# A change to a kernel

A Trainium2 kernel in raw Bass. Each change is traced through the code before it is run; then its result is given, and at the end why.

## The inputs

From the reference program:

~~~python
kernel_name = 'mk_prb_d1_jaxref_r8_3a9162'
~~~

The reference program's inputs, by name, type and shape:

~~~text
L0_attn_x: float32 [8, 512, 128]
L0_attn_norm_w: float32 [128]
L0_attn_in_proj_w: float32 [512, 128]
L0_attn_conv_w: float32 [256, 1, 4]
L0_attn_conv_b: float32 [256]
L0_attn_x_proj_w: float32 [40, 256]
L0_attn_dt_proj_w: float32 [256, 8]
L0_attn_dt_proj_b: float32 [256]
L0_attn_A_log: float32 [256, 16]
L0_attn_D_param: float32 [256]
L0_attn_out_proj_w: float32 [128, 256]
L0_ffn_w_router: float32 [8, 128]
L0_ffn_w_gate: float32 [8, 128, 352]
L0_ffn_w_up: float32 [8, 128, 352]
L0_ffn_w_down: float32 [8, 352, 128]
~~~

## The kernel

This version passes the check below. Parts that the changes do not touch are left out, as marked.

~~~python
import numpy as np
import concourse.bass as bass
from concourse import mybir
from contextlib import ExitStack
FP32 = mybir.dt.float32
ALU = mybir.AluOpType
# ... lines 7 to 13 stand in the diff
    NT = NB * TT
    NH = 2
    C = NH * P
    S = 16
# ... lines 18 to 27 stand in the diff
            return ctx.enter_context(nc.sbuf_tensor(name, shape, dt))
        def sem(name):
            return ctx.enter_context(nc.semaphore(name))
# ... lines 31 to 38 stand in the diff
        xp_sb = sb("xp_sb", [P, NH, R + 2 * S])
        dtw_sb = sb("dtw_sb", [R, C])
        dtb_sb = sb("dtb_sb", [P, NH])
        a_sb = sb("a_sb", [P, NH, S])
        d_sb = sb("d_sb", [P, NH])
        wo_sb = sb("wo_sb", [P, NH, H])
        wr_sb = sb("wr_sb", [P, E])
        wg_sb = sb("wg_sb", [P, E, F])
        wu_sb = sb("wu_sb", [P, E, F])
        wd_sb = sb("wd_sb", [P, E, 3, H])
        x_sb = sb("x_sb", [P, NT, H])
        stat = sb("stat", [P, NT, 6])
        tmp = [sb(f"tmp{i}", [P, NT]) for i in range(4)]
# ... lines 52 to 62 stand in the diff
        key = sb("key", [P, NT, E])
        m1 = sb("m1", [P, NT])
        m2 = sb("m2", [P, NT])
# ... lines 66 to 75 stand in the diff
        duT = [sb(f"duT{i}", [P, TT, C]) for i in range(2)]
# ... lines 77 to 99 stand in the diff
        def wait(eng, name, val):
# ... lines 101 to 120 stand in the diff
        def _(act):
# ... lines 122 to 128 stand in the diff
            act.wait_ge(s["st"], ST_LN)
            nc.scalar.activation(tmp[1][:, :], tmp[0][:, :], ACT.Sqrt).then_inc(s["rms_rt"], 1)
            act.wait_ge(s["st"], ST_RMS)
            nc.scalar.activation(tmp[1][:, :], tmp[0][:, :], ACT.Sqrt).then_inc(s["rms_rt"], 1)
            act.wait_ge(s["st"], ST_NORM)
            def rescale(b):
                act.wait_ge(s["xn_w"], b * TT + TT)
                wait(act, "xh_pe", b)
                for t in range(TT):
                    nc.scalar.activation(xh_st[:, t, :], xn_st[:, t, :], ACT.Copy,
# ... lines 139 to 145 stand in the diff
            rescale(0)
            with act.Fori(1, NB) as b:
# ... lines 148 to 226 stand in the diff
            nc.gpsimd.tensor_scalar(a_sb[:, :, :], a_sb[:, :, :], -1.0, 1.0, ALU.mult, ALU.mult).then_inc(s["w_scaled"], 1)
            nc.gpsimd.tensor_scalar(wz_sb[:, :], win_sb[:, C:2 * C], nw_sb[:, 0:1], 1.0, ALU.mult, ALU.mult).then_inc(s["w_scaled"], 1)
            nc.gpsimd.tensor_scalar(wk_sb[:, 0, :], win_sb[:, 0:C], nw_sb[:, 0:1], 1.0, ALU.mult, ALU.mult).then_inc(s["w_scaled"], 1)
            pool.wait_ge(s["w_scaled"], 3)
            for k in range(K - 1, -1, -1):
                nc.gpsimd.tensor_tensor(wk_sb[:, k, :], wk_sb[:, 0, :], cw_sb[:, k, :], ALU.mult).then_inc(s["w_scaled"], 1)
            with pool.Fori(0, NB) as b:
# ... lines 234 to 249 stand in the diff
                    front(b + 1, 1 - q, k)
            def gate(b, q):
                for hf in range(NH):
                    pool.wait_ge(s["g_sum"], 2 * b + hf + 1)
                    if hf == 0:
# ... lines 255 to 292 stand in the diff
            cnt = [0]
            def st(ins):
                cnt[0] += 1
                ins.then_inc(s["st"], 1)
                dve.wait_ge(s["st"], cnt[0])
# ... lines 298 to 321 left out
            st(nc.vector.tensor_tensor(a[:, :], a[:, :], var[:, :], ALU.mult))
            st(nc.vector.tensor_scalar(v1[:, :], a[:, :], RMS_EPS, None, ALU.add))
            assert cnt[0] == ST_RMS
            inverse_root(rms, 2)
# ... lines 326 to 338 stand in the diff
            dve.wait_ge(s["lgmm"], NT)
            bcast = lambda v: v[:, :].unsqueeze(2).to_broadcast([P, NT, E])
            ranks = rank_sb[:, :].unsqueeze(1).to_broadcast([P, NT, E])
            dve.wait_ge(s["in_small"], SMALL)
            st(nc.vector.tensor_copy(lg[:, :, :].rearrange("p n e -> p (n e)"), bank[2][:, 0:NT * E]))
            for m, oh in ((m1, oh1), (m2, oh2)):
                st(nc.vector.tensor_reduce(m[:, :], lg[:, :, :], AX.X, ALU.max))
                st(nc.vector.tensor_tensor(key[:, :, :], lg[:, :, :], bcast(m), ALU.is_equal))
                st(nc.vector.tensor_tensor(key[:, :, :], key[:, :, :], ranks, ALU.mult))
                st(nc.vector.tensor_reduce(kk[:, :], key[:, :, :], AX.X, ALU.max))
                st(nc.vector.tensor_tensor(oh[:, :, :], bcast(kk), ranks, ALU.is_equal))
                if m is m1:
# ... lines 351 to 384 stand in the diff
                    dve.wait_ge(s["da_rdy"], 2 * n + hf + 1)
                    dve.wait_ge(s["dbu_rdy"], 2 * n + hf + 1)
                    if hf == 0:
                        wait(dve, "ht_rdy", 2 * (n - 1))
# ... lines 389 to 405 left out
            def skip(b, q):
                wait(dve, "o_mm", b)
                for hf in range(NH):
                    dve.wait_ge(s["yb_mm"], 2 * b + hf + 1)
                    nc.vector.scalar_tensor_tensor(g_sb[:, hf, :], u_sb[q][:, hf, :], d_sb[:, hf:hf + 1], FB[hf][:, :],
                                                   ALU.mult, ALU.add).then_inc(s["g_sum"], 1)
            def store(b):
                dve.wait_ge(s["o_mm"], b + 1)
# ... lines 414 to 420 stand in the diff
                if k > 0:
# ... lines 422 to 440 stand in the diff
        def _(pe):
            MM = nc.tensor.matmul
            pe.wait_ge(s["in_small"], SMALL)
            def turn(b):
                for t in range(TT):
                    pe.wait_ge(s["xn_w"], b * TT + t + 1)
                    if t == 0:
                        wait(pe, "xnT_a", b)
                    last = nc.tensor.transpose(bank[0][:, t * P:(t + 1) * P], xn_st[:, t, :], id_sb[:, :])
                last.then_inc(s["xn_pe"], 1)
                for t in range(TT):
# ... lines 452 to 454 left out
                    last = nc.tensor.transpose(bank[1][:, t * P:(t + 1) * P], xh_st[:, t, :], id_sb[:, :])
                last.then_inc(s["xh_pe"], 1)
                pe.wait_ge(s["xnT_a"], b + 1)
                for t in range(TT):
                    MM(bank[2][:, bass.ds((b * TT + t) * E, E)], xnT_st[:, t * P:(t + 1) * P], wr_sb[:, :],
                       start=True, stop=True).then_inc(s["lgmm"], 1)
# ... lines 461 to 490 stand in the diff
                        last = nc.tensor.transpose(DBU[hf][:, t * P:(t + 1) * P], dbuT[k % 2][:, t, hf * P:(hf + 1) * P], id_sb[:, :])
                    last.then_inc(s["dbu_rdy"], 1)
            def h_turn(b, k):
                n = b * S + k
                pe.wait_ge(s["h_rdy"], 2 * n + 2)
                for i in range(2):
                    wait(pe, "y_acc", TT * (n - 1) + 2 * i + 2)
                    for t in (2 * i, 2 * i + 1):
                        for hf in range(NH):
# ... lines 500 to 539 stand in the diff
                    else:
                        wait(pe, "o_rdy", b - 1)
                    for t in (2 * i, 2 * i + 1):
                        for hf in range(NH):
                            last = nc.tensor.transpose(FB[1 - i][:, (t % 2) * C + hf * P:(t % 2) * C + (hf + 1) * P],
                                                       du[:, hf, t * P:(t + 1) * P], id_sb[:, :])
                    last.then_inc(s["dut_mm"], 1)
            def y_turn(b):
# ... lines 548 to 550 left out
                for hf in range(NH):
                    for t in range(TT):
                        last = nc.tensor.transpose(FB[hf][:, t * P:(t + 1) * P], y_sb[:, t, hf * P:(hf + 1) * P], id_sb[:, :])
                    last.then_inc(s["yb_mm"], 1)
            def project(b):
                pe.wait_ge(s["g_rdy"], 2 * b + 2)
                if not isinstance(b, int) or b < NB - 1:
                    pe.wait_ge(s["g_sum"], 2 * b + 2)
                for t in range(TT):
                    for hf in range(NH):
# ... lines 561 to 599 stand in the diff
    import concourse.bacc as bacc
    from concourse.bass_utils import run_bass_kernel_spmd
    def halves(a):
        a = np.asarray(a)
        return a.reshape(2, 128, -1).transpose(1, 0, 2)
    arrays = {
# ... lines 606 to 615 left out
        "w_out": halves(np.asarray(L0_attn_out_proj_w).T),
        "w_router": np.asarray(L0_ffn_w_router).T,
        "w_gate": np.asarray(L0_ffn_w_gate),
        "w_up": np.asarray(L0_ffn_w_up),
# ... lines 620 to 625 stand in the diff
    for name in _IN:
        a = np.ascontiguousarray(arrays[name])
# ... lines 628 to 633 stand in the diff
~~~

## The check

Each version is built for the chip and then run in the instruction-level simulator with its race detector on. The run must end, and the outputs must be finite and agree with the reference within bounds. A version can fail by a data race, a semaphore race, a deadlock, NaN or inf, wrong values, a read of memory that it has not written, or a refusal by the build. The simulator fills memory that was never written with NaN and refuses most reads of bytes that still belong to an earlier tile.

## Change 1, to the kernel above

~~~diff
--- before.py
+++ after.py
@@ -7,7 +7,7 @@
 ACT = mybir.ActivationFunctionType
 AX = mybir.AxisListType
 def build(nc, x, norm_w, w_in, conv_w, conv_b, x_proj, dt_proj, dt_b, a_log, d_par, w_out,
-          w_router, w_gate, w_up, w_down, ident, rank8, out):
+          w_router, w_gate, w_up, w_down, ident, rank8, before, steps, x_slots, y_slots, out):
     P = 128
     NB, T, H = 8, 512, 128
     TT = T // P
@@ -18,10 +18,14 @@
     K = conv_w.shape[0]
     R = dt_proj.shape[0]
     E, F = w_gate.shape[0], w_gate.shape[2]
-    FC = [(0, 128), (128, 128), (256, F - 256)]
+    FC = [(f, min(128, F - f)) for f in range(0, F, 128)]
+    NJ = 72
+    assert NJ * P >= 2 * NT * P + E * (P - 1) and x_slots.shape[0] == NJ * P
+    MB = NJ // (NB - 2)
+    NG = 4
     LN_EPS = 1e-5
     RMS_EPS = float(np.finfo(np.float32).eps)
-    ST_LN, ST_RMS, ST_NORM, ST_TOP = 7, 15, 20, 33
+    ST_LN, ST_RMS, ST_NORM, ST_TOP, ST_SEL, ST_SLOT, ST_TILE = 7, 15, 20, 33, 34, 55, 59
     ctx = ExitStack()
     with ctx:
         def sb(name, shape, dt=FP32):
@@ -31,8 +35,6 @@
         id_sb = sb("id_sb", [P, P])
         rank_sb = sb("rank_sb", [P, E])
         nw_sb = sb("nw_sb", [P, 1])
-        win_sb = sb("win_sb", [P, NH * C])
-        cw_sb = sb("cw_sb", [P, K, C])
         wk_sb = sb("wk_sb", [P, K, C])
         wz_sb = sb("wz_sb", [P, C])
         cb_sb = sb("cb_sb", [P, NH])
@@ -52,11 +54,12 @@
         mean = sb("mean", [P, NT])
         rstd = sb("rstd", [P, NT])
         rms = sb("rms", [P, NT])
-        xn_st = sb("xn_st", [P, TT, H])
-        xh_st = sb("xh_st", [P, TT, H])
-        xnT = sb("xnT", [P, NB * T])
+        xn_all = sb("xn_all", [P, NT, H])
+        before_sb = sb("before_sb", [P, P])
+        ones_sb = sb("ones_sb", [P, P])
+        steps_sb = sb("steps_sb", [P, NT + NJ])
+        zero_sb = sb("zero_sb", [P, NT])
         xhT = sb("xhT", [P, NB, T + K - 1])
-        xnT_st = sb("xnT_st", [P, T])
         lg = sb("lg", [P, NT, E])
         oh1 = sb("oh1", [P, NT, E])
         oh2 = sb("oh2", [P, NT, E])
@@ -66,10 +69,26 @@
         kk = sb("kk", [P, NT])
         p1 = sb("p1", [P, NT])
         p2 = sb("p2", [P, NT])
-        gates = sb("gates", [P, NT, E])
+        sel = sb("sel", [P, NT, E])
+        rank = sb("rank", [P, NT, E])
+        tot = sb("tot", [P, NT, E])
+        incl = sb("incl", [P, NT, E])
+        tiles = sb("tiles", [P, E])
+        ends = sb("ends", [P, E])
+        base = sb("base", [P, E])
+        slot = sb("slot", [P, 2, NT], mybir.dt.int32)
+        tkey = sb("tkey", [1, NJ, E])
+        tsum = sb("tsum", [1, NJ])
+        texp = sb("texp", [1, NJ], mybir.dt.int32)
         acc = x_sb
-        sg = sb("sg", [P, 3, T])
-        hT = sb("hT", [P, 3, T])
+        xs = [sb(f"xs{i}", [P, H]) for i in range(2)]
+        xT = sb("xT", [P, P])
+        th = sb("th", [P, F])
+        ga = sb("ga", [P, F])
+        hid = sb("hid", [P, F])
+        hidT = sb("hidT", [P, len(FC), P])
+        ys = [sb(f"ys{i}", [P, H]) for i in range(2)]
+        yg = sb("yg", [P, NG, 2, H])
         u_sb = [sb(f"u_sb{i}", [P, NH, T]) for i in range(2)]
         zs_sb = [sb(f"zs_sb{i}", [P, NH, T]) for i in range(2)]
         delta = [sb(f"delta{i}", [P, NH, T]) for i in range(2)]
@@ -77,23 +96,29 @@
         bc_sb = [sb(f"bc_sb{i}", [P, TT, 2 * S]) for i in range(2)]
         dtr_sb = sb("dtr_sb", [R, T])
         sp_m = sb("sp_m", [P, NH, T])
-        sp_a = sb("sp_a", [P, NH, T])
         sp_y = sb("sp_y", [P, NH, T])
         sp_l = sb("sp_l", [P, NH, T])
         sp_d = sb("sp_d", [P, NH, T])
         du = sb("du", [P, NH, T])
         dbuT = [sb(f"dbuT{i}", [P, TT, C]) for i in range(2)]
-        parts = [xnT[:, i * NH * T:(i + 1) * NH * T].rearrange("p (a c) -> p a c", a=NH) for i in range(4)]
-        da, h_sb = parts[0:2], parts[2:4]
+        da = [sb(f"da{i}", [P, NH, T]) for i in range(2)]
+        h_sb = [sb(f"h_sb{i}", [P, NH, T]) for i in range(2)]
         y_sb = sb("y_sb", [P, TT, C])
         g_sb = sb("g_sb", [P, NH, T])
+        xn_st = h_sb[1][:, 0, :].rearrange("p (t h) -> p t h", h=H)
+        xh_st = h_sb[1][:, 1, :].rearrange("p (t h) -> p t h", h=H)
+        win_sb = sp_l[:, 0, :]
+        xnT_st = sp_l[:, 1, :]
+        cw_sb = y_sb[:, :, :]
+        assert NH * C == T and K == TT
         bank = [ctx.enter_context(nc.psum_tensor(f"bank{i}", [P, 512], FP32)) for i in range(8)]
         DBU = bank[0:2]
         HT = [bank[2 + q][:, :].rearrange("p (a c) -> p a c", a=2) for q in range(2)]
         FB = bank[4:6]
-        names = """in_small in_taps in_x in_moe w_scaled a_ready stats_bn st rms_rt xn_w xh_w xn_pe xnT_a xnT_c xh_pe xhT_c
-                   lgmm lg_c rt exp_rt rt_p x_pad acc_w g_mm u_mm sg_rdy ht_w y_mm ep_acc gates_rdy
-                   dbuT_rdy dbu_rdy da_rdy h_rdy ht_rdy y_acc
+        GB, UB = bank[6], bank[7]
+        names = """in_small in_taps in_x in_moe fill w_scaled ones xn_c rk_mm scat xs_in0 xs_in1 xt_mm xt_rdy th_rdy ga_rdy hid_rdy hq_mm hq_rdy dn_mm ys_rdy ys_out0 ys_out1 gat0 gat1 gat2 gat3 comb dbuT_a g_init sp_corr a_ready stats_bn st rms_rt xn_w xh_w xn_pe xnT_a xnT_c xh_pe xhT_c
+                   lgmm lg_c rt exp_rt rt_p x_pad acc_w g_mm u_mm
+                   dbuT_p dbu_rdy da_rdy h_rdy ht_rdy y_acc
                    xc_mm u_rdy dtr_mm dtr_rdy v_mm v_out bc_mm bc_rdy z_mm z_rdy sp_exp sp_ln
                    sp_pool delta_rdy du_rdy dut_mm dut_rdy yb_mm g_sum g_rdy o_mm o_rdy o_out pool_go""".split()
         s = {k: sem(k) for k in names}
@@ -101,20 +126,51 @@
             if isinstance(val, int) and val <= 0:
                 return
             eng.wait_ge(s[name], val)
+        MOE = [k for k in range(S) if k % 4 != 3]
+        assert len(MOE) == MB and MB % 2 == 0
+        def tile_of(b, k):
+            return (b - 1) * MB + sum(m < k for m in MOE)
+        def par_of(k):
+            return sum(m < k for m in MOE) % 2
+        def half_of(b, k):
+            return (b - 1) * (MB // 2) + sum(m < k for m in MOE) // 2
         block = ctx.enter_context(nc.Block())
         x_v = x.rearrange("(n p) h -> p n h", p=P)
         out_v = out.rearrange("(n p) h -> p n h", p=P)
-        SMALL = 16 * 12
+        SMALL = 16 * 14
+        zblk = g_sb[:, 0, 0:P]
         @block.sync
         def _(sp):
             for b in range(NB):
                 sp.dma_start(x_sb[:, b * TT:(b + 1) * TT, :], x_v[:, b * TT:(b + 1) * TT, :]).then_inc(s["in_x"], 16)
+            sp.wait_ge(s["ones"], 3)
+            sp.dma_start(x_slots.rearrange("(p a) h -> p (a h)", p=P).rearrange("p (r c) -> p r c", c=P),
+                         zblk[:, :].unsqueeze(1).to_broadcast([P, NJ, P])).then_inc(s["fill"], 16)
             sp.dma_start(wg_sb[:, :, :], w_gate.rearrange("e h f -> h e f")).then_inc(s["in_moe"], 16)
             sp.dma_start(wu_sb[:, :, :], w_up.rearrange("e h f -> h e f")).then_inc(s["in_moe"], 16)
             for c, (f0, fn) in enumerate(FC):
                 sp.dma_start(wd_sb[0:fn, :, c, :], w_down[:, f0:f0 + fn, :].rearrange("e f h -> f e h")).then_inc(s["in_moe"], 16)
+            def load(j, q):
+                wait(sp, "xt_mm", j - 1)
+                sp.dma_start(xs[q][:, :], x_slots[bass.ds(j * P, P), :]).then_inc(s[f"xs_in{q}"], 16)
+            def store(j, q):
+                sp.wait_ge(s["ys_rdy"], j + 1)
+                sp.dma_start(y_slots[bass.ds(j * P, P), :], ys[q][:, :]).then_inc(s[f"ys_out{q}"], 16)
+            sp.wait_ge(s["scat"], 16 * 2 * NT)
+            load(0, 0)
+            load(1, 1)
+            store(0, 0)
+            with sp.Fori(1, NJ // 2) as i:
+                load(2 * i, 0)
+                store(2 * i - 1, 1)
+                load(2 * i + 1, 1)
+                store(2 * i, 0)
+            store(NJ - 1, 1)
             for b in range(NB):
-                sp.wait_ge(s["o_rdy"], b + 1)
+                if b < NB - 1:
+                    sp.wait_ge(s["comb"], 2 * TT * (b + 1))
+                else:
+                    sp.wait_ge(s["o_rdy"], NB)
                 sp.dma_start(out_v[:, b * TT:(b + 1) * TT, :], acc[:, b * TT:(b + 1) * TT, :]).then_inc(s["o_out"], 16)
             sp.wait_ge(s["o_out"], 16 * NB)
         @block.scalar
@@ -122,7 +178,7 @@
             for dst, src in ((id_sb[:, :], ident), (rank_sb[:, :], rank8), (nw_sb[:, :], norm_w), (win_sb[:, :], w_in),
                              (cb_sb[:, :], conv_b), (dtb_sb[:, :], dt_b), (d_sb[:, :], d_par), (dtw_sb[:, :], dt_proj),
                              (wr_sb[:, :], w_router), (xp_sb[:, :, :], x_proj), (wo_sb[:, :, :], w_out),
-                             (a_sb[:, :, :], a_log)):
+                             (a_sb[:, :, :], a_log), (before_sb[:, :], before), (steps_sb[:, :], steps)):
                 act.dma_start(dst, src).then_inc(s["in_small"], 16)
             act.wait_ge(s["in_small"], SMALL)
             nc.scalar.activation(a_sb[:, :, :], a_sb[:, :, :], ACT.Exp).then_inc(s["a_ready"], 1)
@@ -139,7 +195,6 @@
                                          scale=rms[:, bass.ds(b * TT + t, 1)]).then_inc(s["xh_w"], 1)
                 act.wait_ge(s["xn_pe"], b + 1)
                 wait(act, "lgmm", TT * b)
-                act.wait_ge(s["xnT_c"], b + 1)
                 nc.scalar.activation(xnT_st[:, :], bank[0][:, :], ACT.Copy).then_inc(s["xnT_a"], 1)
                 act.wait_ge(s["xh_pe"], b + 1)
                 nc.scalar.activation(xhT[:, bass.ds(b, 1), K - 1:], bank[1][:, :], ACT.Copy).then_inc(s["xhT_c"], 1)
@@ -148,79 +203,103 @@
                 rescale(b)
             act.wait_ge(s["st"], ST_TOP)
             nc.scalar.activation(p2[:, :], kk[:, :], ACT.Exp).then_inc(s["exp_rt"], 1)
-            def gate_silu(b):
-                for e in range(E):
-                    for c, (f0, fn) in enumerate(FC):
-                        m = b * E + e
-                        act.wait_ge(s["g_mm"], m * 3 + c + 1)
-                        wait(act, "ht_w", 3 * (m - 1) + c + 1)
-                        nc.scalar.activation(sg[0:fn, c, :], bank[c][0:fn, :], ACT.Silu).then_inc(s["sg_rdy"], 1)
-            gate_silu(0)
-            with act.Fori(1, NB) as b:
-                gate_silu(b)
-            def step(b, q, k, more):
+            def step(b, q, k, more, moe, edge):
                 n = b * S + k
+                if edge:
+                    wait(act, "dbu_rdy", 2 * (n - 1))
+                    if k == 0:
+                        act.wait_ge(s["dut_rdy"], 2 * b + 2)
+                    for t in range(TT):
+                        last = nc.scalar.activation(dbuT[k % 2][:, t, :], duT[q][:, t, :], ACT.Copy,
+                                                    scale=bc_sb[q][:, t, k:k + 1])
+                    last.then_inc(s["dbuT_a"], 1)
                 for hf in range(NH):
                     wait(act, "h_rdy", 2 * (n - 2) + hf + 1)
                     if k == 0 and hf == 0:
                         act.wait_ge(s["delta_rdy"], b + 1)
                     nc.scalar.activation(da[k % 2][:, hf, :], delta[q][:, hf, :], ACT.Exp,
                                          scale=a_sb[:, hf, k:k + 1]).then_inc(s["da_rdy"], 1)
+                if moe:
+                    experts(b, k)
                 if more:
                     front(b + 1, 1 - q, k)
+            def experts(b, k):
+                j, here, prev = tile_of(b, k), k in MOE, k - 1 in MOE
+                if prev:
+                    act.wait_ge(s["hq_mm"], j)
+                    wait(act, "dn_mm", j - 1)
+                    nc.scalar.activation(hidT[:, :, :].rearrange("p c t -> p (c t)"), GB[:, 0:len(FC) * P],
+                                         ACT.Copy).then_inc(s["hq_rdy"], 1)
+                if here:
+                    act.wait_ge(s["xt_mm"], j + 1)
+                    wait(act, "u_mm", j)
+                    nc.scalar.activation(xT[:, :], UB[:, 0:P], ACT.Copy).then_inc(s["xt_rdy"], 1)
+                if prev:
+                    q = 1 - par_of(k) if here else par_of(k - 1)
+                    act.wait_ge(s["dn_mm"], j)
+                    wait(act, f"ys_out{q}", 16 * half_of(b, k - 1))
+                    nc.scalar.activation(ys[q][:, :], UB[:, 0:H], ACT.Copy).then_inc(s["ys_rdy"], 1)
+                if here:
+                    act.wait_ge(s["g_mm"], j + 1)
+                    wait(act, "ga_rdy", j)
+                    nc.scalar.activation(th[:, :], GB[:, 0:F], ACT.Tanh, scale=0.5).then_inc(s["th_rdy"], 1)
             def front(b, q, k):
-                if k == 4:
+                if k == 5:
                     wait(act, "g_sum", 2 * (b - 1))
                     wait(act, "du_rdy", b - 1)
                     for hf in range(NH):
                         act.wait_ge(s["xc_mm"], 2 * b + hf + 1)
                         nc.scalar.activation(u_sb[q][:, hf, :], FB[hf][:, :], ACT.Silu,
                                              bias=cb_sb[:, hf:hf + 1]).then_inc(s["u_rdy"], 1)
+                if k == 6:
                     act.wait_ge(s["dtr_mm"], b + 1)
                     nc.scalar.activation(dtr_sb[:, :], FB[0][0:R, :], ACT.Copy).then_inc(s["dtr_rdy"], 1)
-                if k == 6:
-                    wait(act, "delta_rdy", b)
-                    for hf in range(NH):
-                        act.wait_ge(s["v_mm"], 2 * b + hf + 1)
-                        nc.scalar.activation(sp_m[:, hf, :], FB[1 - hf][:, :], ACT.Relu, bias=dtb_sb[:, hf:hf + 1])
-                        nc.scalar.activation(sp_a[:, hf, :], FB[1 - hf][:, :], ACT.Abs,
-                                             bias=dtb_sb[:, hf:hf + 1]).then_inc(s["v_out"], 1)
-                    act.wait_ge(s["v_out"], 2 * b + 2)
-                    nc.scalar.activation(sp_y[:, :, :], sp_a[:, :, :], ACT.Exp, scale=-1.0).then_inc(s["sp_exp"], 1)
-                    act.wait_ge(s["sp_pool"], 4 * b + 1)
-                    nc.scalar.activation(sp_l[:, :, :], sp_d[:, :, :], ACT.Ln).then_inc(s["sp_ln"], 1)
-                if k == 7:
+                if k in (7, 8):
+                    hf = k - 7
+                    if hf == 0:
+                        wait(act, "delta_rdy", b)
+                    act.wait_ge(s["v_mm"], 2 * b + hf + 1)
+                    nc.scalar.activation(sp_m[:, hf, :], FB[1 - hf][:, :], ACT.Relu, bias=dtb_sb[:, hf:hf + 1])
+                    nc.scalar.activation(sp_y[:, hf, :], FB[1 - hf][:, :], ACT.Abs,
+                                         bias=dtb_sb[:, hf:hf + 1]).then_inc(s["v_out"], 1)
+                    act.wait_ge(s["v_out"], 2 * b + hf + 1)
+                    nc.scalar.activation(sp_y[:, hf, :], sp_y[:, hf, :], ACT.Exp, scale=-1.0).then_inc(s["sp_exp"], 1)
+                if k == 9:
                     act.wait_ge(s["bc_mm"], b + 1)
                     nc.scalar.activation(bc_sb[q][:, :, :], FB[1][:, 0:TT * 2 * S].rearrange("p (t c) -> p t c", t=TT),
                                          ACT.Copy).then_inc(s["bc_rdy"], 1)
-                if k == 9:
+                    act.wait_ge(s["sp_pool"], 2 * b + 1)
+                    nc.scalar.activation(sp_l[:, :, :], sp_d[:, :, :], ACT.Ln).then_inc(s["sp_ln"], 1)
+                if k == 11:
                     wait(act, "g_rdy", 2 * (b - 1))
                     for hf in range(NH):
                         act.wait_ge(s["z_mm"], 2 * b + hf + 1)
                         nc.scalar.activation(zs_sb[q][:, hf, :], FB[hf][:, :], ACT.Silu).then_inc(s["z_rdy"], 1)
-                if k in (13, 14):
-                    i = k - 13
+                if k in (14, 15):
+                    i = k - 14
                     act.wait_ge(s["dut_mm"], 2 * b + i + 1)
                     nc.scalar.activation(duT[q][:, 2 * i:2 * i + 2, :], FB[1 - i][:, :].rearrange("p (a c) -> p a c", a=2),
                                          ACT.Copy).then_inc(s["dut_rdy"], 1)
             for k in range(S):
                 front(0, 0, k)
-            act.wait_ge(s["y_mm"], NB * E)
-            for k in range(S):
-                step(0, 0, k, True)
+            for k in range(S):
+                step(0, 0, k, True, False, True)
             with act.Fori(0, (NB - 2) // 2) as j:
                 for k in range(S):
-                    step(2 * j + 1, 1, k, True)
+                    step(2 * j + 1, 1, k, True, True, False)
                 for k in range(S):
-                    step(2 * j + 2, 0, k, True)
-            for k in range(S):
-                step(NB - 1, 1, k, False)
+                    step(2 * j + 2, 0, k, True, True, False)
+            for k in range(S):
+                step(NB - 1, 1, k, False, False, True)
         @block.gpsimd
         def _(pool):
             with nc.allow_non_contiguous_dma(reason="taps over all partitions"):
                 pool.dma_start(cw_sb[:, :, :].rearrange("p k c -> p (k c)"),
                                conv_w.rearrange("(a k) c -> a (k c)", a=1).to_broadcast([P, K * C])).then_inc(s["in_taps"], 16)
             nc.gpsimd.memset(xhT[:, :, 0:K - 1], 0.0).then_inc(s["x_pad"], 1)
+            nc.gpsimd.memset(ones_sb[:, :], 1.0).then_inc(s["ones"], 1)
+            nc.gpsimd.memset(zero_sb[:, :], 0.0).then_inc(s["ones"], 1)
+            nc.gpsimd.memset(zblk, 0.0).then_inc(s["ones"], 1)
             pool.wait_ge(s["in_small"], SMALL)
             pool.wait_ge(s["in_taps"], 16)
             pool.wait_ge(s["a_ready"], 1)
@@ -234,16 +313,18 @@
                 pool.wait_ge(s["xn_w"], b * TT + TT)
                 nc.gpsimd.tensor_tensor(acc[:, bass.ds(b * TT, TT), :], x_sb[:, bass.ds(b * TT, TT), :], xn_st[:, :, :],
                                         ALU.add).then_inc(s["acc_w"], 1)
-            def step(b, q, k, more, back):
+                nc.gpsimd.tensor_copy(xn_all[:, bass.ds(b * TT, TT), :], xn_st[:, :, :]).then_inc(s["xn_c"], 1)
+            def step(b, q, k, more, back, edge):
                 n = b * S + k
-                wait(pool, "dbu_rdy", 2 * (n - 1))
-                if k == 0:
-                    pool.wait_ge(s["dut_rdy"], 2 * b + 2)
-                pool.sem_inc(s["pool_go"], 1)
-                for t in range(TT):
-                    last = nc.gpsimd.tensor_scalar(dbuT[k % 2][:, t, :], duT[q][:, t, :], bc_sb[q][:, t, k:k + 1], 1.0,
-                                                   ALU.mult, ALU.mult)
-                last.then_inc(s["dbuT_rdy"], 1)
+                if not edge:
+                    pool.wait_ge(s["dbu_rdy"], 2 * (n - 1))
+                    if k == 0:
+                        pool.wait_ge(s["dut_rdy"], 2 * b + 2)
+                    pool.sem_inc(s["pool_go"], 1)
+                    for t in range(TT):
+                        last = nc.gpsimd.tensor_scalar(dbuT[k % 2][:, t, :], duT[q][:, t, :], bc_sb[q][:, t, k:k + 1], 1.0,
+                                                       ALU.mult, ALU.mult)
+                    last.then_inc(s["dbuT_p"], 1)
                 if back and k == 3:
                     gate(b - 1, 1 - q)
                 if more:
@@ -255,38 +336,52 @@
                         pool.wait_ge(s["z_rdy"], 2 * b + 2)
                     nc.gpsimd.tensor_tensor(g_sb[:, hf, :], g_sb[:, hf, :], zs_sb[q][:, hf, :], ALU.mult).then_inc(s["g_rdy"], 1)
             def front(b, q, k):
-                if k == 6:
-                    pool.wait_ge(s["sp_exp"], b + 1)
+                if k == 8:
+                    pool.wait_ge(s["sp_exp"], 2 * b + 2)
                     pool.sem_inc(s["pool_go"], 1)
                     nc.gpsimd.tensor_scalar(sp_d[:, :, :], sp_y[:, :, :], 1.0, 1.0, ALU.add, ALU.mult).then_inc(s["sp_pool"], 1)
-                    pool.wait_ge(s["sp_pool"], 4 * b + 1)
+                if k == 9:
+                    pool.wait_ge(s["sp_corr"], b + 1)
+                    nc.gpsimd.tensor_tensor(sp_m[:, :, :], sp_m[:, :, :], sp_y[:, :, :], ALU.subtract).then_inc(s["sp_pool"], 1)
+                if k == 10:
+                    pool.wait_ge(s["sp_pool"], 2 * b + 2)
                     pool.wait_ge(s["sp_ln"], b + 1)
-                    pool.sem_inc(s["pool_go"], 1)
-                    nc.gpsimd.tensor_scalar(sp_d[:, :, :], sp_d[:, :, :], -1.0, 1.0, ALU.add, ALU.mult).then_inc(s["sp_pool"], 1)
-                    pool.wait_ge(s["sp_pool"], 4 * b + 2)
-                    nc.gpsimd.tensor_tensor(sp_y[:, :, :], sp_y[:, :, :], sp_d[:, :, :], ALU.subtract).then_inc(s["sp_pool"], 1)
-                if k == 7:
-                    pool.wait_ge(s["sp_pool"], 4 * b + 3)
-                    nc.gpsimd.tensor_tensor(sp_l[:, :, :], sp_l[:, :, :], sp_y[:, :, :], ALU.add).then_inc(s["sp_pool"], 1)
-                if k == 8:
-                    pool.wait_ge(s["sp_pool"], 4 * b + 4)
                     wait(pool, "da_rdy", 2 * S * (b - 1))
                     nc.gpsimd.tensor_tensor(delta[q][:, :, :], sp_l[:, :, :], sp_m[:, :, :], ALU.add).then_inc(s["delta_rdy"], 1)
-                if k == 9:
+                if k == 11:
                     pool.wait_ge(s["delta_rdy"], b + 1)
                     wait(pool, "dut_mm", 2 * b)
                     nc.gpsimd.tensor_tensor(du[:, :, :], delta[q][:, :, :], u_sb[q][:, :, :], ALU.mult).then_inc(s["du_rdy"], 1)
+            def scatter(n0, n1):
+                for n in range(n0, n1):
+                    for c in range(2):
+                        nc.gpsimd.indirect_dma_start(x_slots, bass.IndirectOffsetOnAxis(ap=slot[:, c, n:n + 1], axis=0),
+                                                     xn_all[:, n, :], None).then_inc(s["scat"], 16)
+            def gather(n):
+                wait(pool, "comb", 2 * (n - NG + 1))
+                for c in range(2):
+                    nc.gpsimd.indirect_dma_start(yg[:, n % NG, c, :], None, y_slots,
+                                                 bass.IndirectOffsetOnAxis(ap=slot[:, c, n:n + 1], axis=0)).then_inc(s[f"gat{n % NG}"], 16)
             for k in range(S):
                 front(0, 0, k)
-            for k in range(S):
-                step(0, 0, k, True, False)
+            pool.wait_ge(s["st"], ST_SLOT)
+            pool.wait_ge(s["fill"], 16)
+            pool.wait_ge(s["xn_c"], NB)
+            scatter(0, 20)
+            for k in range(S):
+                step(0, 0, k, True, False, True)
+            scatter(20, NT)
             with pool.Fori(0, (NB - 2) // 2) as j:
                 for k in range(S):
-                    step(2 * j + 1, 1, k, True, True)
+                    step(2 * j + 1, 1, k, True, True, False)
                 for k in range(S):
-                    step(2 * j + 2, 0, k, True, True)
-            for k in range(S):
-                step(NB - 1, 1, k, False, True)
+                    step(2 * j + 2, 0, k, True, True, False)
+            pool.wait_ge(s["ys_out0"], 16 * NJ // 2)
+            pool.wait_ge(s["ys_out1"], 16 * NJ // 2)
+            for k in range(S):
+                step(NB - 1, 1, k, False, True, True)
+                gather(2 * k)
+                gather(2 * k + 1)
             gate(NB - 1, 1)
         @block.vector
         def _(dve):
@@ -326,13 +421,12 @@
             def norm(b):
                 wait(dve, "xh_w", TT * b)
                 wait(dve, "acc_w", b)
+                wait(dve, "xn_c", b)
                 wait(dve, "xn_pe", b)
                 for t in range(TT):
                     i = b * TT + t
                     nc.vector.tensor_scalar(xn_st[:, t, :], x_sb[:, bass.ds(i, 1), :], mean[:, bass.ds(i, 1)],
                                             rstd[:, bass.ds(i, 1)], ALU.subtract, ALU.mult).then_inc(s["xn_w"], 1)
-                dve.wait_ge(s["xn_pe"], b + 1)
-                nc.vector.tensor_copy(xnT[:, bass.ds(b * T, T)], bank[0][:, :]).then_inc(s["xnT_c"], 1)
             norm(0)
             with dve.Fori(1, NB) as b:
                 norm(b)
@@ -351,34 +445,44 @@
                     st(nc.vector.scalar_tensor_tensor(lg[:, :, :], oh[:, :, :], -3.0e38, lg[:, :, :], ALU.mult, ALU.add))
             st(nc.vector.tensor_tensor(kk[:, :], m2[:, :], m1[:, :], ALU.subtract))
             assert cnt[0] == ST_TOP
+            st(nc.vector.tensor_tensor(sel[:, :, :], oh1[:, :, :], oh2[:, :, :], ALU.add))
+            assert cnt[0] == ST_SEL
             dve.wait_ge(s["exp_rt"], 1)
             st(nc.vector.tensor_scalar(p1[:, :], p2[:, :], 1.0, None, ALU.add))
             st(nc.vector.reciprocal(p1[:, :], p1[:, :]))
             st(nc.vector.tensor_tensor(p2[:, :], p2[:, :], p1[:, :], ALU.mult))
-            st(nc.vector.tensor_tensor(oh1[:, :, :], oh1[:, :, :], bcast(p1), ALU.mult))
-            st(nc.vector.tensor_tensor(oh2[:, :, :], oh2[:, :, :], bcast(p2), ALU.mult))
-            st(nc.vector.tensor_tensor(gates[:, :, :], oh1[:, :, :], oh2[:, :, :], ALU.add))
+            st(nc.vector.tensor_scalar(p1[:, :], p1[:, :], 0.5, None, ALU.mult))
+            st(nc.vector.tensor_scalar(p2[:, :], p2[:, :], 0.5, None, ALU.mult))
+            dve.wait_ge(s["rk_mm"], 2)
+            flat = lambda v: v[:, :, :].rearrange("p n e -> p (n e)")
+            st(nc.vector.tensor_copy(flat(rank), bank[2][:, 0:NT * E]))
+            st(nc.vector.tensor_copy(flat(tot), bank[2][:, NT * E:2 * NT * E]))
+            dve.wait_ge(s["ones"], 2)
+            for e in range(E):
+                last = nc.vector.tensor_tensor_scan(incl[:, :, e], tot[:, :, e], zero_sb[:, :], 0.0, ALU.add, ALU.add)
+            st(last)
+            st(nc.vector.tensor_tensor(rank[:, :, :], rank[:, :, :], incl[:, :, :], ALU.add))
+            st(nc.vector.tensor_tensor(rank[:, :, :], rank[:, :, :], tot[:, :, :], ALU.subtract))
+            st(nc.vector.tensor_tensor(key[:, :, :].rearrange("p n e -> p e n"),
+                                       incl[:, NT - 1, :].unsqueeze(2).to_broadcast([P, E, NT]),
+                                       steps_sb[:, 0:NT].unsqueeze(1).to_broadcast([P, E, NT]), ALU.is_gt))
+            st(nc.vector.tensor_reduce(tiles[:, :], key[:, :, :].rearrange("p n e -> p e n"), AX.X, ALU.add))
+            st(nc.vector.tensor_tensor_scan(ends[:, :], tiles[:, :], zero_sb[:, 0:E], 0.0, ALU.add, ALU.add))
+            st(nc.vector.tensor_tensor(base[:, :], ends[:, :], tiles[:, :], ALU.subtract))
+            st(nc.vector.scalar_tensor_tensor(rank[:, :, :], base[:, :].unsqueeze(1).to_broadcast([P, NT, E]), float(P),
+                                              rank[:, :, :], ALU.mult, ALU.add))
+            for c, oh in enumerate((oh1, oh2)):
+                st(nc.vector.tensor_tensor(key[:, :, :], oh[:, :, :], rank[:, :, :], ALU.mult))
+                st(nc.vector.tensor_reduce(kk[:, :], key[:, :, :], AX.X, ALU.add))
+                st(nc.vector.tensor_copy(slot[:, c, :], kk[:, :]))
+            assert cnt[0] == ST_SLOT, cnt
+            st(nc.vector.tensor_tensor(tkey[:, :, :], ends[0:1, :].unsqueeze(1).to_broadcast([1, NJ, E]),
+                                       steps_sb[0:1, NT:].unsqueeze(2).to_broadcast([1, NJ, E]), ALU.is_le))
+            st(nc.vector.tensor_reduce(tsum[:, :], tkey[:, :, :], AX.X, ALU.add))
+            st(nc.vector.tensor_scalar(texp[:, :], tsum[:, :], float(E - 1), None, ALU.min))
+            st(nc.vector.memset(GB[:, :], 0.0))
+            assert cnt[0] == ST_TILE, cnt
             dve.wait_ge(s["acc_w"], NB)
-            def experts(b):
-                for e in range(E):
-                    m = b * E + e
-                    for c, (f0, fn) in enumerate(FC):
-                        dve.wait_ge(s["sg_rdy"], 3 * m + c + 1)
-                        dve.wait_ge(s["u_mm"], 3 * m + c + 1)
-                        if c == 0:
-                            wait(dve, "y_mm", m)
-                        nc.vector.tensor_tensor(hT[0:fn, c, :], sg[0:fn, c, :], bank[3 + c][0:fn, :],
-                                                ALU.mult).then_inc(s["ht_w"], 1)
-                    dve.wait_ge(s["y_mm"], m + 1)
-                    wait(dve, "ep_acc", m * TT)
-                    for t in range(TT):
-                        i = b * TT + t
-                        nc.vector.scalar_tensor_tensor(acc[:, bass.ds(i, 1), :], bank[6][:, t * H:(t + 1) * H],
-                                                       gates[:, bass.ds(i, 1), e], acc[:, bass.ds(i, 1), :],
-                                                       ALU.mult, ALU.add).then_inc(s["ep_acc"], 1)
-            experts(0)
-            with dve.Fori(1, NB) as b:
-                experts(b)
             def scans(b, k):
                 n = b * S + k
                 for hf in range(NH):
@@ -414,7 +518,23 @@
                 a_b = acc[:, bass.ds(b * TT, TT), :]
                 nc.vector.tensor_tensor(a_b, FB[0][:, :].rearrange("p (t c) -> p t c", t=TT), a_b,
                                         ALU.add).then_inc(s["o_rdy"], 1)
-            def step(b, q, k, back):
+            def experts(b, k):
+                j = tile_of(b, k)
+                dve.wait_ge(s["th_rdy"], j + 1)
+                wait(dve, "hid_rdy", j)
+                nc.vector.scalar_tensor_tensor(ga[:, :], th[:, :], 1.0, GB[:, 0:F], ALU.add, ALU.mult).then_inc(s["ga_rdy"], 1)
+                dve.wait_ge(s["ga_rdy"], j + 1)
+                dve.wait_ge(s["u_mm"], j + 1)
+                wait(dve, "hq_mm", j)
+                nc.vector.tensor_tensor(hid[:, :], ga[:, :], UB[:, 0:F], ALU.mult).then_inc(s["hid_rdy"], 1)
+            def combine(n):
+                dve.wait_ge(s[f"gat{n % NG}"], 32 * (n // NG + 1))
+                for c, p in enumerate((p1, p2)):
+                    if c:
+                        dve.wait_ge(s["comb"], 2 * n + 1)
+                    nc.vector.scalar_tensor_tensor(acc[:, n, :], yg[:, n % NG, c, :], p[:, n:n + 1], acc[:, n, :],
+                                                   ALU.mult, ALU.add).then_inc(s["comb"], 1)
+            def step(b, q, k, more, back, moe):
                 if back and k == 2:
                     skip(b - 1, 1 - q)
                 scans(b, k)
@@ -422,19 +542,32 @@
                     sums(b, q, k - 1)
                 elif back:
                     sums(b - 1, 1 - q, S - 1)
-                if back and k == 10:
+                if moe and k in MOE:
+                    experts(b, k)
+                if more and k == 9:
+                    dve.wait_ge(s["sp_pool"], 2 * b + 3)
+                    nc.vector.scalar_tensor_tensor(sp_y[:, :, :], sp_d[:, :, :], -1.0, sp_y[:, :, :], ALU.add,
+                                                   ALU.subtract).then_inc(s["sp_corr"], 1)
+                if back and k == 13:
                     store(b - 1)
-            dve.wait_ge(s["ep_acc"], NB * E * TT)
-            for k in range(S):
-                step(0, 0, k, False)
+                if not more and k > 0:
+                    combine(2 * k - 2)
+                    combine(2 * k - 1)
+            dve.wait_ge(s["sp_pool"], 1)
+            nc.vector.scalar_tensor_tensor(sp_y[:, :, :], sp_d[:, :, :], -1.0, sp_y[:, :, :], ALU.add,
+                                           ALU.subtract).then_inc(s["sp_corr"], 1)
+            for k in range(S):
+                step(0, 0, k, True, False, False)
             with dve.Fori(0, (NB - 2) // 2) as j:
                 for k in range(S):
-                    step(2 * j + 1, 1, k, True)
+                    step(2 * j + 1, 1, k, True, True, True)
                 for k in range(S):
-                    step(2 * j + 2, 0, k, True)
-            for k in range(S):
-                step(NB - 1, 1, k, True)
+                    step(2 * j + 2, 0, k, True, True, True)
+            for k in range(S):
+                step(NB - 1, 1, k, False, True, False)
             sums(NB - 1, 1, S - 1)
+            combine(NT - 2)
+            combine(NT - 1)
             skip(NB - 1, 1)
             store(NB - 1)
         @block.tensor
@@ -461,30 +594,12 @@
             turn(0)
             with pe.Fori(1, NB) as b:
                 turn(b)
-            pe.wait_ge(s["in_moe"], 16 * 5)
-            pe.wait_ge(s["xhT_c"], NB)
-            pe.wait_ge(s["st"], ST_TOP)
-            def experts(b):
-                for e in range(E):
-                    m = b * E + e
-                    for c, (f0, fn) in enumerate(FC):
-                        rhs = xnT[:, bass.ds(b * T, T)]
-                        wait(pe, "ht_w", 3 * (m - 1) + c + 1)
-                        MM(bank[c][0:fn, :], wg_sb[:, e, f0:f0 + fn], rhs, start=True, stop=True).then_inc(s["g_mm"], 1)
-                        MM(bank[3 + c][0:fn, :], wu_sb[:, e, f0:f0 + fn], rhs, start=True, stop=True).then_inc(s["u_mm"], 1)
-                    pe.wait_ge(s["ht_w"], 3 * m + 3)
-                    wait(pe, "ep_acc", m * TT)
-                    for t in range(TT):
-                        for c, (f0, fn) in enumerate(FC):
-                            last = MM(bank[6][:, t * H:(t + 1) * H], hT[0:fn, c, t * P:(t + 1) * P], wd_sb[0:fn, e, c, :],
-                                      start=(c == 0), stop=(c == 2))
-                    last.then_inc(s["y_mm"], 1)
-            experts(0)
-            with pe.Fori(1, NB) as b:
-                experts(b)
-            def dbu_turn(b, k):
+            def dbu_turn(b, k, edge):
                 n = b * S + k
-                pe.wait_ge(s["dbuT_rdy"], n + 1)
+                if edge:
+                    pe.wait_ge(s["dbuT_a"], n + 1 if b == 0 else n + 1 - (NB - 2) * S)
+                else:
+                    pe.wait_ge(s["dbuT_p"], n + 1 - S)
                 for hf in range(NH):
                     wait(pe, "h_rdy", 2 * (n - 1) + hf + 1)
                     for t in range(TT):
@@ -500,40 +615,41 @@
                             last = nc.tensor.transpose(HT[i][:, t % 2, hf * P:(hf + 1) * P], h_sb[k % 2][:, hf, t * P:(t + 1) * P], id_sb[:, :])
                     last.then_inc(s["ht_rdy"], 1)
             def front(b, q, k):
-                if k in (2, 3):
-                    hf = k - 2
-                    if not isinstance(b, int) or b > 1:
+                if k in (2, 3, 4, 5):
+                    hf, taps = (k - 2) // 2, (0, 1) if k % 2 == 0 else (2, 3)
+                    if k % 2 == 0 and (not isinstance(b, int) or b > 1):
                         pe.wait_ge(s["g_sum"], 2 * (b - 2) + hf + 1)
-                    for tap in range(K):
+                    for tap in taps:
                         last = MM(FB[hf][:, :], wk_sb[:, tap, hf * P:(hf + 1) * P], xhT[:, bass.ds(b, 1), tap:tap + T],
                                   start=(tap == 0), stop=(tap == K - 1))
-                    last.then_inc(s["xc_mm"], 1)
-                if k == 4:
+                    if k % 2:
+                        last.then_inc(s["xc_mm"], 1)
+                if k == 6:
                     pe.wait_ge(s["u_rdy"], 2 * b + 2)
                     for hf in range(NH):
                         last = MM(FB[0][0:R, :], xp_sb[:, hf, 0:R], u_sb[q][:, hf, :], start=(hf == 0), stop=(hf == 1))
                     last.then_inc(s["dtr_mm"], 1)
-                if k in (5, 6):
-                    hf = k - 5
+                if k in (7, 8):
+                    hf = k - 7
                     pe.wait_ge(s["dtr_rdy"], b + 1)
                     MM(FB[1 - hf][:, :], dtw_sb[:, hf * P:(hf + 1) * P], dtr_sb[:, :], start=True, stop=True).then_inc(s["v_mm"], 1)
-                if k == 6:
+                if k == 9:
                     pe.wait_ge(s["v_out"], 2 * b + 1)
                     for t in range(TT):
                         for hf in range(NH):
                             last = MM(FB[1][:, t * 2 * S:(t + 1) * 2 * S], u_sb[q][:, hf, t * P:(t + 1) * P], xp_sb[:, hf, R:],
                                       start=(hf == 0), stop=(hf == 1))
                     last.then_inc(s["bc_mm"], 1)
-                if k in (7, 8):
-                    hf = k - 7
+                if k in (10, 11):
+                    hf = k - 10
                     if hf == 0:
                         pe.wait_ge(s["v_out"], 2 * b + 2)
                     else:
                         pe.wait_ge(s["bc_rdy"], b + 1)
                     MM(FB[hf][:, :], wz_sb[:, hf * P:(hf + 1) * P], xhT[:, bass.ds(b, 1), K - 1:], start=True,
                        stop=True).then_inc(s["z_mm"], 1)
-                if k in (13, 14):
-                    i = k - 13
+                if k in (14, 15):
+                    i = k - 14
                     pe.wait_ge(s["du_rdy"], b + 1)
                     if i == 0:
                         pe.wait_ge(s["z_rdy"], 2 * b + 2)
@@ -561,39 +677,85 @@
                         last = MM(FB[0][:, t * H:(t + 1) * H], g_sb[:, hf, t * P:(t + 1) * P], wo_sb[:, hf, :],
                                   start=(hf == 0), stop=(hf == 1))
                 last.then_inc(s["o_mm"], 1)
-            def step(b, q, k, more, back):
-                dbu_turn(b, k)
+            def hidden_turn(j):
+                pe.wait_ge(s["hid_rdy"], j)
+                for c, (f0, fn) in enumerate(FC):
+                    last = nc.tensor.transpose(GB[0:fn, c * P:(c + 1) * P], hid[:, f0:f0 + fn], id_sb[:, :])
+                last.then_inc(s["hq_mm"], 1)
+            def slots_turn(b, k):
+                j, q = tile_of(b, k), par_of(k)
+                pe.wait_ge(s[f"xs_in{q}"], 16 * (half_of(b, k) + 1))
+                wait(pe, "hid_rdy", j)
+                if k - 1 not in MOE:
+                    wait(pe, "ys_rdy", j)
+                nc.tensor.transpose(UB[:, 0:P], xs[q][:, :], id_sb[:, :]).then_inc(s["xt_mm"], 1)
+            def expert(j):
+                return nc.tensor.value_load(texp[0:1, bass.ds(j, 1)], min_val=0, max_val=E - 1)
+            def down(j, e, here):
+                pe.wait_ge(s["hq_rdy"], j)
+                if here:
+                    pe.wait_ge(s["xt_rdy"], j + 1)
+                for c, (f0, fn) in enumerate(FC):
+                    last = MM(UB[:, 0:H], hidT[0:fn, c, :], wd_sb[0:fn, bass.ds(e, 1), c, :], start=(c == 0),
+                              stop=(c == len(FC) - 1))
+                last.then_inc(s["dn_mm"], 1)
+            def gate_up(j, e):
+                pe.wait_ge(s["xt_rdy"], j + 1)
+                wait(pe, "hq_rdy", j)
+                MM(GB[:, 0:F], xT[:, :], wg_sb[:, bass.ds(e, 1), :], start=True, stop=True).then_inc(s["g_mm"], 1)
+                wait(pe, "ys_rdy", j)
+                MM(UB[:, 0:F], xT[:, :], wu_sb[:, bass.ds(e, 1), :], start=True, stop=True).then_inc(s["u_mm"], 1)
+            def step(b, q, k, more, back, moe, edge):
+                here, prev = moe and k in MOE, moe and k - 1 in MOE
+                j = tile_of(b, k)
+                dbu_turn(b, k, edge)
                 if back and k == 1:
                     y_turn(b - 1)
                 if k > 0:
                     h_turn(b, k - 1)
                 elif back:
                     h_turn(b - 1, S - 1)
+                if prev:
+                    hidden_turn(j)
+                if here:
+                    slots_turn(b, k)
                 if more:
                     front(b + 1, 1 - q, k)
-                if back and k == 9:
+                if back and k == 12:
                     if more:
                         pe.wait_ge(s["z_rdy"], 2 * b + 3)
                     project(b - 1)
+                if prev:
+                    down(j, expert(j - 1), here)
+                if here:
+                    gate_up(j, expert(j))
             pe.wait_ge(s["w_scaled"], 7)
             pe.wait_ge(s["xhT_c"], NB)
             pe.wait_ge(s["x_pad"], 1)
             for k in range(S):
                 front(0, 0, k)
-            for k in range(S):
-                step(0, 0, k, True, False)
+                if k == 5:
+                    pe.wait_ge(s["st"], ST_SEL)
+                    pe.wait_ge(s["ones"], 1)
+                    sel_v = sel[:, :, :].rearrange("p n e -> p (n e)")
+                    MM(bank[2][:, 0:NT * E], before_sb[:, :], sel_v, start=True, stop=True).then_inc(s["rk_mm"], 1)
+                    MM(bank[2][:, NT * E:2 * NT * E], ones_sb[:, :], sel_v, start=True, stop=True).then_inc(s["rk_mm"], 1)
+            pe.wait_ge(s["st"], ST_TILE)
+            for k in range(S):
+                step(0, 0, k, True, False, False, True)
+            pe.wait_ge(s["in_moe"], 16 * (2 + len(FC)))
             with pe.Fori(0, (NB - 2) // 2) as j:
                 for k in range(S):
-                    step(2 * j + 1, 1, k, True, True)
+                    step(2 * j + 1, 1, k, True, True, True, False)
                 for k in range(S):
-                    step(2 * j + 2, 0, k, True, True)
-            for k in range(S):
-                step(NB - 1, 1, k, False, True)
+                    step(2 * j + 2, 0, k, True, True, True, False)
+            for k in range(S):
+                step(NB - 1, 1, k, False, True, False, True)
             h_turn(NB - 1, S - 1)
             y_turn(NB - 1)
             project(NB - 1)
 _IN = ["x", "norm_w", "w_in", "conv_w", "conv_b", "x_proj", "dt_proj", "dt_b", "a_log", "d_par", "w_out",
-       "w_router", "w_gate", "w_up", "w_down", "ident", "rank8"]
+       "w_router", "w_gate", "w_up", "w_down", "ident", "rank8", "before", "steps"]
 def kernel(L0_attn_x, L0_attn_norm_w, L0_attn_in_proj_w, L0_attn_conv_w, L0_attn_conv_b, L0_attn_x_proj_w,
            L0_attn_dt_proj_w, L0_attn_dt_proj_b, L0_attn_A_log, L0_attn_D_param, L0_attn_out_proj_w,
            L0_ffn_w_router, L0_ffn_w_gate, L0_ffn_w_up, L0_ffn_w_down):
@@ -620,6 +782,8 @@
         "w_down": np.asarray(L0_ffn_w_down),
         "ident": np.eye(128, dtype=np.float32),
         "rank8": np.tile(8.0 - np.arange(8, dtype=np.float32), (128, 1)),
+        "before": np.triu(np.ones((128, 128), np.float32), 1),
+        "steps": np.tile(np.concatenate([128 * np.arange(32), np.arange(72)]).astype(np.float32), (128, 1)),
     }
     nc = bacc.Bacc("TRN2", target_bir_lowering=False, num_devices=1)
     sent, args = {}, []
@@ -628,6 +792,8 @@
         sent[f"in_{name}"] = a
         args.append(nc.dram_tensor(f"in_{name}", a.shape, mybir.dt.from_np(a.dtype), kind="ExternalInput").ap())
     out = nc.dram_tensor("out", (4096, 128), FP32, kind="ExternalOutput").ap()
-    build(nc, *args, out)
+    x_slots = nc.dram_tensor("x_slots", (72 * 128, 128), FP32, kind="Internal").ap()
+    y_slots = nc.dram_tensor("y_slots", (72 * 128, 128), FP32, kind="Internal").ap()
+    build(nc, *args, x_slots, y_slots, out)
     r = run_bass_kernel_spmd(nc, [sent], core_ids=[0])
     return r.results[0]["out"].reshape(8, 512, 128)
~~~

### Trace

1. The hunks in order. Header: new inputs, `NJ = 72`, `MB = 12`, new ST marks. Buffers: `win_sb` and `xnT_st` become views of `sp_l`, `cw_sb` of `y_sb`, `xn_st`/`xh_st` of `h_sb[1]`; slot, expert and gather buffers arrive; banks 6 and 7 become `GB`, `UB`. Sync: fill, tile loads and stores, then output. Scalar: edge `dbuT`, `experts`, softplus in halves. Pool: `xn_c`, scatter, gather. Vector: ranks, slots, `experts`, `combine`, `store` moved to k = 13. PE: `hidden_turn`, `slots_turn`, `down`, `gate_up`, front moved. Host: `before`, `steps`, two DRAM slot tensors.

2. Does SBUF still fit? F lies in 257..384, since `wd_sb` has three chunks. Taking R = 8 and F = 352: inputs and statistics through `rms` give 61,084 bytes. `xn_all` to `zero_sb` bring 79,036; `xhT` 95,516; routing buffers through `slot` 104,700; `tkey`, `tsum`, `texp` 107,580; the expert buffers and `yg` 119,996; `u_sb`, `zs_sb`, `delta`, `duT` 152,764; `bc_sb`, `dtr_sb` 155,836; four `sp_*` 172,220; `du`, `dbuT` 184,508; `da`, `h_sb` 200,892; `y_sb`, `g_sb` 209,084. The SBUF page's 208 KiB is 212,992. F = 384 adds 76 × 32 = 2,432, which still fits.

3. Are the views dead before reuse? `win_sb` is read by pool before `w_scaled`; Scalar writes `sp_l` at k = 9 after `wait_ge(s["sp_pool"], 2 * b + 1)`, a later pool increment. `xnT_st` is last read by the router matmuls; the same k = 9 waits `bc_mm`, a later matmul, and matmuls complete in order. `cw_sb` is read before `w_scaled` 7, which PE awaits before any `ht_rdy`, and `y_sb` is accumulated only afterwards. `xn_st` is read by the `xn_c` copy; `h_sb[1]` is first written at scan n = 1, behind `du_rdy`, `dut_mm`, `dut_rdy`, `dbuT_a`, `dbu_rdy`, and `du` follows the copy on the same cores and partitions.

4. Fill and scatter: `zblk` is memset, and sync waits `ones` 3. Pool waits `fill` 16, `xn_c` 8 and `ST_SLOT` before scattering. Sync waits `scat` 16·64 = 1024 before any load, the full total. `g_sb` is first written in block 1 at k = 2, after pool has passed the fill wait and fed `dbuT_p`.

5. Count of ST marks: 33, then `sel` 34. Five ops give 39, two copies 41, the scan group 42, rank adds 44, key 45, tiles 46, ends 47, base 48, rank 49, two rounds of three 55, four more 59. Both asserts hold. Capacity: 2·4096 + 8·127 = 9208 ≤ 9216.

6. Tile pipeline. MOE is 0,1,2,4,5,6,8,9,10,12,13,14. Tile 0 (b = 1, k = 0): PE waits `xs_in0` 16 and transposes into UB; Scalar copies `xT`; gate goes to GB and up to UB. Tile 1 at k = 1: `hidden_turn(1)` waits `hid_rdy` 1, so both readers of GB and the reader of UB are done. `slots_turn` writes UB, `down` waits `xt_rdy` 2, and `gate_up` waits `hq_rdy` 1 and `ys_rdy` 1. At k = 3 only the drain runs; at k = 4, j = 3, `slots_turn` waits `ys_rdy` 3. The last trip, b = 6, k = 14, is j = 5·12 + 11 = 71, and it drains at k = 15.
`th`, `ga`, `hid`, `hidT` and `xT` are each overwritten only after `ga_rdy`, `hid_rdy`, `hq_mm`, `dn_mm`, `u_mm` at the preceding count.

7. Is GB wholly written when `hidT` is copied? The short chunk writes `GB[0:fn, ...]` only. The `memset(GB)` precedes `ST_TILE`, which PE waits. `down` uses only `hidT[0:fn]`.

8. Shared DMA semaphores: load j+2 on `xs_in{q}` waits `xt_mm` ≥ j+1, so load j is complete. Store j waits `ys_rdy` j+1, whose copy waited the previous store of that parity. The two gathers of one tile share `gat`, awaited at their sum of 32, and the next user of that slot waits `comb`. Pool waits both `ys_out` at 576 before gathering.

9. Edge counts: block 0 makes 16 `dbuT_a` increments; at b = 7, n + 1 − 96 = 17 + k. For pool, n + 1 − 16 starts at 1. Softplus: k = 9 on Vector awaits 2b+3 for block b+1, the `sp_d` write. Pool's subtract awaits `sp_corr`, and delta awaits `sp_pool` 2b+2 and `sp_ln`. These agree.

10. FB banks: z at k = 10, 11; `project` at k = 12 after `z_rdy` 2b+3; `store` at 13; the dut turn at 14 writes FB[1] and at 15 writes FB[0] after `o_rdy`. The moved order is consistent.

11. Last block, Vector, where `combine` and `store` both change `acc`. Does the moved `store` meet a combine of its own rows? At b = 7, k = 13, the body runs `store(b - 1)` = `store(6)`, writing `acc[:, 24:28, :]` with `.then_inc(s["o_rdy"], 1)`. The next statement is `combine(2 * k - 2)` = `combine(24)`. Its first instruction reads and writes `acc[:, 24, :]`.

12. What separates these two? `combine(24)` waits only `gat0` ≥ 32·7 = 224. Gather 24 is issued by pool after step k = 12, behind `comb` ≥ 2·21 = 42, which combine(20) supplies at k = 11. None of that chain contains `store(6)`. The `comb` 2n+1 wait stands only before the second instruction, c = 1. `store` ends at its increment, and no Vector wait on `o_rdy` exists in the printed lines; PE's and sync's waits on it do not feed `gat0`.

13. Does queue order suffice? The Trainium skill's VectorE page says the drain does not make a same-engine read-after-write safe, and that a semaphore or one intervening Vector op removes the stale read. There is no intervening Vector op here. The kernel itself waits on `comb` between the two halves, and on `cnt` after every `st`. So row 24 is an unordered write then read, and the write-write is unordered too.

14. Neighbours: row 25 follows the `comb` wait at 49, whose increment comes after the store. Rows 0..23 were stored in earlier blocks, with many completed handshakes between. The final `store(7)` reads rows 28..31 after `skip`, `g_rdy` and `o_mm`, which cover combine(31). Only the k = 13 meeting is open.

15. Weighing: the expert pipeline, aliases and counts close, while the `store(6)` to `combine(24)` pair on `acc[:, 24, :]` has no wait on any schedule. The race detector is expected to report it near the end of the run, a data race met before any value comparison.

Verdict before the run: it fails with a data race (chance of passing: 17 in 100).

### Result

The version failed with a data race.

~~~text
RaceCondition: Single-core race (core 0)
READ(x_sb) without proper synchronization with prior op WRITE(x_sb) which is DVE instruction #1103, but this READ is only synchronized with DVE instructions through #1095.
Prior Instruction I-4590 : DVE TensorTensor wait:S[o_mm]>=7 out=[dt.float32@x_sb_set+3072:[[4096, 128], [1, 512]]] in=[dt.float32@bank4_set:[[512, 128], [1, 512]], dt.float32@x_sb_set+3072:[[4096, 128], [1, 512]]] op=AluOpType.add  update:S[o_rdy]++1
Current Instruction I-4592 : DVE TensorScalarPtr wait:S[gat0]>=224 out=[dt.float32@x_sb_set+3072:[[4096, 128], [1, 128]]] in=[dt.float32@yg_set:[[1024, 128], [1, 128]], dt.float32@p1_set+24:[[32, 128], [1, 1]], dt.float32@x_sb_set+3072:[[4096, 128], [1, 128]]] op0=AluOpType.mult reverse0=False op1=AluOpType.add reverse1=False apply_transpose=False is_tensor_scalar_addr=False is_scalar_tensor_tensor=True is_tensor_tensor_scan=False negate_second_output=False  update:S[comb]++1
~~~

## Trying a fix

Steps 11 to 13 already found this fault. The prior write, I-4590, is the add of `store(6)` at k = 13, and I-4592, waiting for `gat0` at 224, is the first half of `combine(24)`; both offsets are 3072 = 24 x 128. Vector needs its own `o_rdy` wait at 7.

~~~diff
--- before.py
+++ after.py
@@ -551,4 +551,6 @@
                 if back and k == 13:
                     store(b - 1)
+                    if not more:
+                        dve.wait_ge(s["o_rdy"], b)
                 if not more and k > 0:
                     combine(2 * k - 2)
~~~

In the last block b is 7, and stores 0 to 6 have made exactly seven increments, so the wait is met by `store(6)` completing and orders rows 24 to 27 before their combines. The eighth increment comes after the wait on Vector. Nothing else must run first, so no deadlock is added. The later `store(7)` follows `combine(31)` through `g_sum`, `g_rdy` and `o_mm`. What remains is a hidden fault in the final output or wrong values, which looks small. Chance of passing: 88 in 100.

The patched version passed the check.

The pass confirms that one `o_rdy` wait closes the reported pair, and that no second fault shows in this check. The patched version was not run on a chip. The wait cures the fault: `store(6)` now completes before the first touch of rows 24 to 27. It gives up only the overlap of that add with `combine(24)`. `store(7)` needed no mending, since it passed with its existing chain.

## Why change 1 failed

The rule comes from the VectorE page: queue order on one engine does not by itself make a read see an earlier write. In the page's measurements a semaphore, one intervening Vector op or strict ordering each removed the stale read; nothing stands between these two instructions, and the patch supplies the semaphore wait. In the passing kernel the expert updates of `acc` were awaited through `ep_acc` before the first step, and each row block then met one `store`.

Chip harm is unclear. The page measured stale data in a `[P,1]` statistic used as the next op's scalar operand and, for a `tensor_copy` of a tile's tail, in the writer's last ≈32 bf16 columns; this reader takes the first 128 of 512 fp32 columns.

The trace in hindsight. Steps 11 to 13 decided it, and they hold. Recounted: `comb` ≥ 2·21 = 42, ST total 59, last tile 71, SBUF 209,084 bytes. The patched version adds one wait and nothing else, so its pass supports the closed steps on space, aliases and the expert pipeline in the simulator. It leaves `store(7)` as it was, so the pass also supports step 14's closure of that store. Step 13 cites the stale-read rule without noting that the stale part measured for a tile operand was the writer's tail. Step 12 limited itself to the printed Vector lines.

To carry over. When a new accumulation shares a buffer with an existing one on VectorE, find for each first touch of a row the wait that covers the other writer's last increment. A wait on the DMA that brings the other operand does not by itself cover the other writer's last increment.
